# A change to a kernel

A Trainium2 kernel in raw Bass. Each change is traced through the code before it is run; then its result is given, and at the end why.

## The inputs

From the reference program:

~~~python
kernel_name = 'mk_adaln_d4_jaxref_r8_522ac5'
~~~

The reference program's inputs, by name, type and shape:

~~~text
L0_attn_x: float32 [16, 256, 128]
L0_attn_W_in: float32 [128, 512]
L0_attn_b_in: float32 [512]
L0_attn_conv_k: float32 [4, 1, 256]
L0_attn_conv_b: float32 [256]
L0_attn_A_log: float32 [256, 16]
L0_attn_W_xp: float32 [256, 48]
L0_attn_b_xp: float32 [48]
L0_attn_W_dt: float32 [16, 256]
L0_attn_b_dt: float32 [256]
L0_attn_D_ssm: float32 [256]
L0_attn_W_out: float32 [256, 128]
L0_attn_b_out: float32 [128]
L0_ffn_w_gate: float32 [352, 128]
L0_ffn_w_up: float32 [352, 128]
L0_ffn_w_down: float32 [128, 352]
L0_c: float32 [16, 128]
L0_wmod: float32 [128, 768]
L1_attn_Wq: float32 [128, 128]
L1_attn_bq: float32 [128]
L1_attn_Wk: float32 [128, 128]
L1_attn_bk: float32 [128]
L1_attn_Wv: float32 [128, 128]
L1_attn_bv: float32 [128]
L1_attn_Wo: float32 [128, 128]
L1_attn_bo: float32 [128]
L1_attn_lq1: float32 [16, 8]
L1_attn_lk1: float32 [16, 8]
L1_attn_lq2: float32 [16, 8]
L1_attn_lk2: float32 [16, 8]
L1_attn_gn_w: float32 [16, 8]
L1_attn_gn_b: float32 [16, 8]
L1_ffn_Wqkv: float32 [6, 128, 3072]
L1_ffn_q_scale: float32 [6, 64]
L1_ffn_k_scale: float32 [6, 64]
L1_ffn_Wo: float32 [6, 1024, 128]
L1_ffn_ln_g: float32 [6, 128]
L1_ffn_ln_b: float32 [6, 128]
L1_ffn_W1: float32 [6, 128, 682]
L1_ffn_b1: float32 [6, 682]
L1_ffn_W2: float32 [6, 341, 128]
L1_ffn_b2: float32 [6, 128]
L1_c: float32 [16, 128]
L1_wmod: float32 [128, 768]
L2_attn_Wq: float32 [128, 128]
L2_attn_bq: float32 [128]
L2_attn_Wk: float32 [128, 32]
L2_attn_bk: float32 [32]
L2_attn_Wv: float32 [128, 32]
L2_attn_bv: float32 [32]
L2_attn_Wo: float32 [128, 128]
L2_attn_bo: float32 [128]
L2_ffn_router_w: float32 [128, 8]
L2_ffn_router_b: float32 [8]
L2_ffn_routed_w1: float32 [8, 128, 64]
L2_ffn_routed_w3: float32 [8, 128, 64]
L2_ffn_routed_w2: float32 [8, 64, 128]
L2_ffn_shared_w1: float32 [2, 128, 64]
L2_ffn_shared_w3: float32 [2, 128, 64]
L2_ffn_shared_w2: float32 [2, 64, 128]
L2_c: float32 [16, 128]
L2_wmod: float32 [128, 768]
L3_attn_w_q: float32 [1024, 128]
L3_attn_w_k: float32 [1024, 128]
L3_attn_w_v: float32 [1024, 128]
L3_attn_w_o: float32 [128, 1024]
L3_ffn_w1: float32 [512, 128]
L3_ffn_b1: float32 [512]
L3_ffn_w2: float32 [128, 512]
L3_ffn_b2: float32 [128]
L3_c: float32 [16, 128]
L3_wmod: float32 [128, 768]
~~~

## The kernel

This version passes the check below. Parts that the changes do not touch are left out, as marked.

~~~python
import itertools
from contextlib import ExitStack
import numpy as np
import concourse.bass as bass
from concourse import mybir
P = 128
ALU = mybir.AluOpType
ACT = mybir.ActivationFunctionType
AX = mybir.AxisListType
F32 = mybir.dt.float32
BF16 = mybir.dt.bfloat16
I32 = mybir.dt.int32
# ... lines 13 to 32 left out
def open_core(nc, ctx, x_in):
    core = Core()
    core.nc, core.ctx = nc, ctx
    core.B, core.S, core.D = x_in.shape
    def sb(name, shape, dt=F32):
        return ctx.enter_context(nc.sbuf_tensor(name, shape, dt))
    core.x = sb("x", [P, core.B, core.S])
    core.mod = sb("mod", [P, LAYERS, 6, core.B])
    core.ident = sb("ident", [P, P])
    core.mean_w = sb("mean_w", [P, P])
    core.center_w = sb("center_w", [P, P])
    core.eps = sb("eps", [P, 1])
    return core
def stage_load(core, T):
    nc, B, S = core.nc, core.B, core.S
    TT = B * S // P
    with ExitStack() as ctx:
        sg = Signals(nc, ctx, "ld")
        def sb(name, shape, dt=F32):
            return ctx.enter_context(nc.sbuf_tensor(name, shape, dt))
# ... lines 53 to 79 left out
        def _(pool):
            pool.memset(core.ident[:, :], 0.0).then_inc(sg["zero"], 1)
# ... lines 82 to 84 left out
            pool.affine_select(out=core.ident[:, :], in_=core.ident[:, :], compare_op=ALU.not_equal, fill=1.0,
                               base=0, pattern=[[-1, P]], channel_multiplier=1).then_inc(sg["ident"], 1)
            pool.wait_ge(sg["ident"], 1)
            pool.wait_ge(sg["const"], 2)
            pool.tensor_tensor(core.center_w[:, :], core.ident[:, :], core.mean_w[:, :], ALU.subtract).then_inc(sg["const"], 1)
        @block.tensor
        def _(pe):
            pe.wait_ge(sg["ident"], 1)
            pe.wait_ge(sg["x_in"], 16)
            for g in range(groups):
                if g >= 2:
                    pe.wait_ge(sg["x_copied"], g - 1)
                for t in range(4):
                    last = pe.transpose(ps_x[:, g % 2, t, :], xin[:, 4 * g + t, :], core.ident[:, :])
# ... lines 99 to 135 left out
def stage_store(core, out):
    nc, B, S = core.nc, core.B, core.S
    TT = B * S // P
    groups = TT // 4
    with ExitStack() as ctx:
        sg = Signals(nc, ctx, "st")
# ... lines 142 to 147 left out
        def _(pe):
            for g in range(groups):
                if g >= 2:
                    pe.wait_ge(sg["x_copied"], g - 1)
                for t in range(4):
                    c = 4 * g + t
                    last = pe.transpose(ps_x[:, g % 2, t, :], x_flat[:, c * P:(c + 1) * P], core.ident[:, :])
# ... lines 155 to 180 left out
    def __init__(self, core, ctx, sg, layer, shift, scale, buffers=None):
        nc = core.nc
        self.core, self.sg, self.layer, self.shift, self.scale = core, sg, layer, shift, scale
# ... lines 184 to 194 left out
        sg, core = self.sg, self.core
# ... lines 196 to 207 left out
        nc, sg, core = self.core.nc, self.sg, self.core
# ... lines 209 to 224 left out
        nc, sg, core = self.core.nc, self.sg, self.core
# ... lines 226 to 238 left out
    return core.nc.vector.scalar_tensor_tensor(out=xb, in0=tmp, scalar=core.mod[:, layer, gate, bass.ds(b, 1)],
                                               in1=xb, op0=ALU.mult, op1=ALU.add)
# ... lines 241 to 245 left out
class SmallHeads:
    H, DH = 16, 8
    def __init__(self, core, ctx, sg, name, causal, v_cols):
        nc, S = core.nc, core.S
        self.core, self.sg, self.causal, self.v_cols = core, sg, causal, v_cols
        def sb(n, shape, dt=F32):
            return ctx.enter_context(nc.sbuf_tensor(f"{name}_{n}", shape, dt))
# ... lines 253 to 264 left out
        if causal:
            self.identb = sb("identb", [P, P], BF16)
            self.maskf = sb("maskf", [P, P])
            self.mask = sb("mask", [P, P], BF16)
# ... lines 269 to 274 left out
    def pool_consts(self, pool):
        sg, nc = self.sg, self.core.nc
# ... lines 277 to 281 left out
        pool.tensor_copy(self.mask[:, :], self.maskf[:, :]).then_inc(sg["mask"], 1)
        pool.tensor_copy(self.identb[:, :], self.core.ident[:, :]).then_inc(sg["mask"], 1)
    def pe(self, pe, n, j):
        sg, H = self.sg, self.H
        def scores(h):
            g, r = h // 4, 32 * (h % 4)
            wait(pe, sg["exp"], H * n + h - 2)
            for qt in range(2):
                ks = self.keys(qt)
                last = pe.matmul(self.ps_s[:, h % 3, qt, 0:ks], self.q[r:r + 8, j, g, qt * P:(qt + 1) * P],
                                 self.k[r:r + 8, j, g, 0:ks], start=True, stop=not self.causal, tile_position=(r, 0))
                if self.causal:
                    last = pe.matmul(self.ps_s[:, h % 3, qt, ks - P:ks], self.identb[:, :], self.mask[:, :],
                                     start=False, stop=True)
            last.then_inc(sg["scores"], 1)
        def turn(h):
            pe.wait_ge(sg["exp"], H * n + h + 1)
            wait(pe, sg["probT"], H * n + h - 1)
            for qt, kt in self.blocks:
                last = pe.transpose(self.ps_t[:, h % 2, kt, qt * P:(qt + 1) * P],
                                    self.prob[:, h % 3, qt, kt * P:(kt + 1) * P], self.core.ident[:, :])
# ... lines 303 to 321 left out
        nc, sg, H = self.core.nc, self.sg, self.H
# ... lines 323 to 345 left out
        nc, sg, H = self.core.nc, self.sg, self.H
# ... lines 347 to 356 left out
    def dve_out(self, dve, n, j, recip, out):
        nc, sg, H = self.core.nc, self.sg, self.H
# ... lines 359 to 363 left out
        for qt in range(2):
            last = nc.vector.tensor_tensor(out[:, qt, :, :], self.ps_o[:, qt, :, :],
                                           recip[:, :, qt:qt + 1].to_broadcast([P, H, self.DH]), ALU.mult)
        last.then_inc(sg["heads_out"], 1)
def shape_constants(T):
    f32 = np.float32
    out = {}
    S, DH, H = T["L0_attn_x"].shape[1], 8, 16
    freq = np.exp(-(np.arange(0, DH, 2, dtype=f32) / f32(DH)) * np.log(f32(10000.0)))
    angle = (np.arange(S, dtype=f32)[:, None] * freq).astype(f32).astype(np.float64)
    rope = np.zeros((P, 3, S), f32)
    for r in range(4):
        for d in range(DH):
# ... lines 377 to 379 left out
            for to in (d, DH + d):
                rope[32 * r + to, 1], rope[32 * r + to, 2] = cos, sin
        rope[32 * r + 2 * DH, 1] = 1.0
    out["L2_rope"] = rope
    def spread(w, swap, group):
        to = np.zeros(w.shape[:-1] + (4, P), w.dtype)
        for h in range(H):
            src = (h // 4 if group else h) * DH
            for d in range(DH):
                to[..., h // 4, 32 * (h % 4) + d] = w[..., src + (d ^ 1 if swap else d)]
        return to
# ... lines 391 to 394 left out
    same = lambda v: twice(v, v)
    out["L2_w_k"] = np.stack([same(spread(wk, s == 1, True)) for s in range(2)], 1)
    b = np.stack([same(spread(bk, s == 1, True)).T for s in range(2)], 1)
# ... lines 398 to 401 left out
    out["L2_w13"] = np.stack([np.concatenate([pair(T[f"L2_ffn_routed_w{k}"]), pair(T[f"L2_ffn_shared_w{k}"])], 1)
                              for k in (1, 3)], 1)
    rows = lambda w: w.reshape(2, w.shape[0] // 2, -1, P).transpose(1, 0, 2, 3).reshape(-1, P, P)
    w2 = np.concatenate([rows(T["L2_ffn_routed_w2"]), rows(T["L2_ffn_shared_w2"])], 0)
# ... lines 406 to 409 left out
    out["L0_cols"] = np.stack([by_tile(T["L0_attn_" + k]) for k in ("conv_b", "b_dt", "D_ssm")]).transpose(2, 0, 1).copy()
    N2 = 2 * T["L0_attn_A_log"].shape[1]
    out["mamba_sel"] = np.repeat(np.eye(N2, dtype=f32)[:, :, None], P, axis=2)
    DIM, WIN = 64, 32
    half = np.arange(0, DIM, 2, dtype=f32)
    inv_freq = (f32(1.0) / f32(10000.0) ** (half / f32(DIM))).astype(f32)
    tok = np.arange(S, dtype=f32)
    ang = (tok[:, None] * inv_freq[None]).astype(f32).astype(np.float64)
    base = ((half + f32(0.4 * DIM)) / f32(1.4 * DIM)).astype(np.float64)
    zoom = base[None] ** ((tok - S // 2) / (WIN // 2)).astype(np.float64)[:, None]
    rope = np.zeros((S, 2, 2, DIM), np.float64)
    for a, m in enumerate((8.0 * zoom, 1.0 / zoom)):
        c, s = np.cos(ang) * m, np.sin(ang) * m
        rope[:, a, 0] = np.concatenate([c, c], 1)
        rope[:, a, 1] = np.concatenate([-s, s], 1)
    out["L1_rope"] = np.ascontiguousarray((2.0 ** LIFT * rope).reshape(2, P, 2, 2, DIM).transpose(1, 0, 2, 3, 4)).astype(f32)
    i, c = (np.arange(P) % WIN)[:, None], np.arange(2 * WIN)[None]
# ... lines 427 to 433 stand in the diff
    wv = T["L1_ffn_Wqkv"][:, :, 2 * H * DIM:]
    out["L1_wvT"] = np.ascontiguousarray(wv.reshape(wv.shape[0], P, H // 2, P).transpose(0, 3, 2, 1).reshape(wv.shape[0], P, -1))
    FF = T["L1_ffn_W2"].shape[1]
    FT = (FF + P - 1) // P
    LL = qs.shape[0]
    tiles = lambda v: np.pad(v, ((0, 0), (0, FT * P - FF))).reshape(LL, FT, P).transpose(0, 2, 1)
    w2 = np.pad(T["L1_ffn_W2"], ((0, 0), (0, FT * P - FF), (0, 0)))
    out["L1_w2"] = np.ascontiguousarray(w2.reshape(LL, FT, P, P).transpose(0, 2, 1, 3).reshape(LL, P, FT * P))
    out["L1_vecs"] = np.concatenate([np.stack([T["L1_ffn_ln_g"], T["L1_ffn_ln_b"], T["L1_ffn_b2"]], 2),
                                     tiles(T["L1_ffn_b1"][:, :FF]), tiles(T["L1_ffn_b1"][:, FF:])], 2)
    out["L3_w_oT"] = np.ascontiguousarray(T["L3_attn_w_o"].T)
    w = np.zeros((P, 2, 4, P), f32)
    b = np.zeros((P, 2, 4), f32)
# ... lines 447 to 451 left out
    out["L1_cols"] = np.stack([T["L1_attn_bo"], T["L1_attn_gn_w"].reshape(-1), T["L1_attn_gn_b"].reshape(-1)], 1)
    lvec = np.zeros((P, 4, 4, DH), f32)
# ... lines 454 to 459 left out
def stage_binary_ffn(core, T):
    nc, B, S = core.nc, core.B, core.S
# ... lines 462 to 464 left out
    with ExitStack() as ctx:
        sg = Signals(nc, ctx, "bf")
        def sb(name, shape, dt=F32):
            return ctx.enter_context(nc.sbuf_tensor("bf_" + name, shape, dt))
# ... lines 469 to 492 left out
        def _(pe):
            pe.wait_ge(sg["w_bin"], 1)
            for k in range(2):
                for t in range(HT):
                    last = pe.transpose(ps_w[:, k, t, :], raw[:, k, t, :], core.ident[:, :])
# ... lines 498 to 560 left out
class Quantizer:
    STEPS = 11
    def __init__(self, core, sb, sg, name, blocks):
        self.nc, self.sg, self.name = core.nc, sg, name
# ... lines 565 to 572 left out
        nc, sg, name = self.nc, self.sg, self.name
# ... lines 574 to 577 left out
    def pool(self, pool, n):
        sg, name = self.sg, self.name
        pool.wait_ge(sg[name + "_sign"], n + 1)
        pool.wait_ge(sg[name + "_half"], n + 1)
        pool.tensor_tensor(self.sign[:, :, :], self.sign[:, :, :], self.half[:, :, :].to_broadcast([P, self.blocks, 16]),
                           ALU.mult).then_inc(sg[name + "_signed"], 1)
    def dve(self, dve, n, src, dst, read=0):
        nc, sg, name, shape = self.nc, self.sg, self.name, [P, self.blocks, 16]
# ... lines 586 to 598 left out
        done(nc.vector.tensor_tensor(self.mag[:, :, :], self.mag[:, :, :], self.amax[:, :, :].to_broadcast(shape), ALU.mult))
# ... lines 600 to 620 left out
def stage_fp4_ffn(core, T):
    nc, B, S = core.nc, core.B, core.S
    I = T["L0_ffn_w_gate"].shape[0]
# ... lines 624 to 627 left out
    with ExitStack() as ctx:
        sg = Signals(nc, ctx, "fp")
        def sb(name, shape, dt=F32):
            return ctx.enter_context(nc.sbuf_tensor("fp_" + name, shape, dt))
# ... lines 632 to 667 left out
        def run(eng, first, item):
            first()
# ... lines 670 to 675 left out
        def _(pool):
# ... lines 677 to 682 left out
            def first():
# ... lines 684 to 694 left out
            run(pool, first, item)
        @block.tensor
        def _(pe):
            def turn_h(n, j):
                pe.wait_ge(sg["h_fixed"], n + 1)
                wait(pe, sg["h_tok"], n)
                for t in range(2):
                    last = pe.transpose(ps_a[:, t * P:(t + 1) * P], h_fixed[:, j, t * P:(t + 1) * P], core.ident[:, :])
                last.then_inc(sg["h_turned"], 1)
            def turn_weights():
                pe.wait_ge(sg["qw_done"], 1)
                m = 0
                for k in range(2):
                    for t in range(IT):
                        wait(pe, sg["wT"], m - 1)
                        src = wraw[:, (k * IT + t) * DB:(k * IT + t + 1) * DB, :].rearrange(flat)
                        pe.transpose((ps_t, ps_o)[m % 2][:, 0:P], src, core.ident[:, :]).then_inc(sg["w_turned"], 1)
                        m += 1
                for t in range(IT):
                    pe.wait_ge(sg["wT"], m - 1)
                    pe.transpose((ps_t, ps_o)[m % 2][0:rows[t], 0:P], down[:, t * P:t * P + rows[t]], core.ident[:, :]).then_inc(sg["w_turned"], 1)
                    m += 1
                pe.wait_ge(sg["wT"], m)
            def project(n):
                pe.wait_ge(sg["qx_done"], n + 1)
                wait(pe, sg["hqT"], n)
                for t in range(2):
                    last = pe.transpose(ps_b[:, t * P:(t + 1) * P], hq[:, t, :], core.ident[:, :])
# ... lines 723 to 730 left out
            def back(n):
                pe.wait_ge(sg["qh_done"], n + 1)
                for t in range(IT):
                    wait(pe, sg["hidT"], IT * n + t)
                    for k in range(2):
                        last = pe.transpose(ps_t[0:rows[t], k * P:(k + 1) * P], hidq[:, k, t * P:t * P + rows[t]], core.ident[:, :])
# ... lines 737 to 742 left out
            def first():
# ... lines 744 to 756 left out
            run(pe, first, item)
            back(B - 1)
        @block.scalar
        def _(act):
# ... lines 761 to 788 left out
            def first():
# ... lines 790 to 804 left out
            run(act, first, item)
            hidden_turned(B - 1)
        @block.vector
        def _(dve):
# ... lines 809 to 823 left out
            def first():
# ... lines 825 to 841 left out
            run(dve, first, item)
# ... lines 843 to 846 left out
def stage_gqa_attention(core, T):
    nc, B, S = core.nc, core.B, core.S
    H, DH, R, K, TOP = 16, 8, 4, 32, 16
    PAIRS, GROUPS = H // 2 * B, H // R * B
    ITEM = H // 2
    SLOTS = ITEM * (B + 4)
    with ExitStack() as ctx:
        sg = Signals(nc, ctx, "gq")
        def sb(name, shape, dt=F32):
            return ctx.enter_context(nc.sbuf_tensor("gq_" + name, shape, dt))
# ... lines 857 to 868 left out
        mask = sb("mask", [P, S])
# ... lines 870 to 890 left out
        def _(sp):
# ... lines 892 to 897 left out
            sp.dma_start(bv[:, :], T["L2_attn_bv"].rearrange("(a n) -> a n", a=1).to_broadcast([P, 32])).then_inc(sg["w_in"], 16)
# ... lines 899 to 902 left out
        def _(pool):
            pool.memset(v[:, :, :, :, :], 0.0).then_inc(sg["v_zero"], 1)
            pool.memset(mask[:, :], 0.0).then_inc(sg["mask_zero"], 1)
# ... lines 906 to 909 left out
            pool.affine_select(out=mask[:, P:2 * P], in_=mask[:, P:2 * P], compare_op=ALU.is_ge, fill=-1e30,
# ... lines 911 to 935 left out
        def _(pe):
# ... lines 937 to 960 left out
            def scores(p, side, qt):
# ... lines 962 to 971 left out
                last = pe.matmul(ps_s[:, side, qt, 0:keys], q[r:r + K, j, g, qt * P:(qt + 1) * P], k[r:r + K, j, g, 0:keys],
                                 start=True, stop=True, tile_position=(r, 0))
                if qt == 1:
                    last.then_inc(sg["scores"], 1)
            def scores_turned(p, side, kt):
# ... lines 977 to 984 left out
                to = ps_st[:, side, 2 * P * kt:2 * P + P * kt]
                last = pe.matmul(to, k[r:r + K, j, g, kt * P:(kt + 1) * P], q[r:r + K, j, g, kt * P:S],
                                 start=True, stop=True, tile_position=(r, 0))
                if kt == 1:
                    last.then_inc(sg["scores_turned"], 1)
            def turn_max(G):
# ... lines 991 to 993 left out
                for t in range(2):
                    last = pe.transpose(ps_x[:, 0, t * P:(t + 1) * P], nmax[:, G % 2, t, :], core.ident[:, :])
                last.then_inc(sg["max_turned"], 1)
            def weigh(G):
# ... lines 998 to 1002 left out
                for kt in range(2):
                    for r in range(R):
                        last = pe.matmul(ps_o[32 * r:32 * r + 32, 0, kt * P:S], v[:, n % 2, kt, g, :],
                                         prob[:, G % 2, r, 2 * P * kt:2 * P + P * kt],
                                         start=(kt == 0), stop=(kt == 1), tile_position=(0, 32 * r))
                last.then_inc(sg["weighed"], 1)
            def turn_out(G):
# ... lines 1010 to 1013 left out
                for t in range(2):
                    last = pe.transpose(ps_x[:, 1, t * P:(t + 1) * P], o_sb[:, G % 2, t * P:(t + 1) * P], core.ident[:, :])
                last.then_inc(sg["o_turned"], 1)
            def turn_item(n):
                pe.wait_ge(sg["o_tok"], 4 * (n + 1))
                pe.wait_ge(sg["v_in"], min(n + 3, B))
                for t in range(2):
                    last = pe.transpose(ps_i[:, 0, t * P:(t + 1) * P], o_tok[:, n % 2, t, :], core.ident[:, :])
# ... lines 1022 to 1025 left out
            for slot in range(SLOTS):
# ... lines 1027 to 1044 left out
                first, second = due(slot, 3, 1, PAIRS), due(slot, 8, 1, PAIRS)
                for half in range(2):
                    for side in range(2):
                        if first is not None:
                            scores(first, side, half)
# ... lines 1050 to 1100 left out
        def _(dve):
# ... lines 1102 to 1121 left out
            def maxima(p):
# ... lines 1123 to 1128 left out
                for side in range(2):
                    c = 32 * (2 * (p % 2) + side) + TOP
                    for qt in range(2):
                        last = nc.vector.tensor_tensor_reduce(
                            out=masked[:, side, qt, P * (1 - qt):S], in0=ps_s[:, side, qt, 0:P * (qt + 1)], in1=mask[:, P * (1 - qt):S],
# ... lines 1134 to 1139 left out
            def normalise(G):
# ... lines 1141 to 1147 left out
                for t in range(2):
                    last = nc.vector.tensor_tensor(o_tok[:, n % 2, t, 32 * g:32 * g + 32].rearrange("p (r d) -> p r d", r=R),
                                                   turned[:, t, :, 0:DH],
                                                   recip[:, G % 2, t, :].rearrange("p (r a) -> p r a", a=1).to_broadcast([P, R, DH]), ALU.mult)
# ... lines 1152 to 1169 left out
def stage_diff_attention(core, T):
    nc, B, S = core.nc, core.B, core.S
    H, DH, R, K = 16, 8, 4, 32
    PAIRS, GROUPS = H // 2 * B, H // R * B
    ITEM = H // 2
    SLOTS = ITEM * (B + 4)
    with ExitStack() as ctx:
        sg = Signals(nc, ctx, "df")
        def sb(name, shape, dt=F32):
            return ctx.enter_context(nc.sbuf_tensor("df_" + name, shape, dt))
# ... lines 1180 to 1215 left out
        def _(sp):
# ... lines 1217 to 1220 left out
            sp.dma_start(bv[:, :], T["L1_attn_bv"].rearrange("(a n) -> a n", a=1).to_broadcast([P, P])).then_inc(sg["w_in"], 16)
# ... lines 1222 to 1231 left out
        def _(pe):
# ... lines 1233 to 1251 left out
            def scores(p, side, qt):
# ... lines 1253 to 1261 left out
                last = pe.matmul(ps_s[:, side, qt, :], q[r:r + K, j, g, qt * P:(qt + 1) * P], k[r:r + K, j, g, :],
                                 start=True, stop=True, tile_position=(r, 0))
                if qt == 1:
                    last.then_inc(sg["scores"], 1)
            def scores_turned(p, side, kt):
# ... lines 1267 to 1274 left out
                last = pe.matmul(ps_st[:, side, kt, :], k[r:r + K, j, g, kt * P:(kt + 1) * P], q[r:r + K, j, g, :],
                                 start=True, stop=True, tile_position=(r, 0))
                if kt == 1:
                    last.then_inc(sg["scores_turned"], 1)
            def turn_max(G):
# ... lines 1280 to 1282 left out
                for t in range(2):
                    last = pe.transpose(ps_x[:, 0, t * P:(t + 1) * P], nmax[:, G % 2, t, :], core.ident[:, :])
                last.then_inc(sg["max_turned"], 1)
            def weigh(G):
# ... lines 1287 to 1291 left out
                for kt in range(2):
                    for r in range(R):
                        last = pe.matmul(ps_o[32 * r:32 * r + 32, 0, :], v[:, n % 2, kt, R * g + r, :], prob[:, G % 2, r, kt, :],
                                         start=(kt == 0), stop=(kt == 1), tile_position=(0, 32 * r))
                last.then_inc(sg["weighed"], 1)
            def turn_out(G):
# ... lines 1298 to 1301 left out
                for t in range(2):
                    last = pe.transpose(ps_x[:, 1, t * P:(t + 1) * P], o_sb[:, G % 2, t * P:(t + 1) * P], core.ident[:, :])
                last.then_inc(sg["o_turned"], 1)
            def turn_item(n):
                pe.wait_ge(sg["o_tok"], 4 * (n + 1))
                pe.wait_ge(sg["v_in"], min(n + 3, B))
                for t in range(2):
                    last = pe.transpose(ps_i[:, 0, t * P:(t + 1) * P], o_tok[:, n % 2, t, :], core.ident[:, :])
# ... lines 1310 to 1320 left out
            for slot in range(SLOTS):
# ... lines 1322 to 1340 left out
                first, second = due(slot, 3, 1, PAIRS), due(slot, 8, 1, PAIRS)
                for half in range(2):
                    for side in range(2):
                        if first is not None:
                            scores(first, side, half)
# ... lines 1346 to 1413 left out
        def _(dve):
# ... lines 1415 to 1457 left out
            def normalise(G):
# ... lines 1459 to 1465 left out
                for t in range(2):
                    last = nc.vector.tensor_tensor(o_tok[:, n % 2, t, 32 * g:32 * g + 32].rearrange("p (r d) -> p r d", r=R),
                                                   turned[:, t, :, 0:DH],
                                                   recip[:, G % 2, t, :].rearrange("p (r a) -> p r a", a=1).to_broadcast([P, R, DH]), ALU.mult)
# ... lines 1470 to 1504 left out
def stage_causal_attention(core, T):
    nc, B, S = core.nc, core.B, core.S
    OT = T["L3_attn_w_q"].shape[0] // P
    INV = float(OT * P) ** -0.5
    with ExitStack() as ctx:
        sg = Signals(nc, ctx, "ca")
        def sb(name, shape, dt=F32):
            return ctx.enter_context(nc.sbuf_tensor("ca_" + name, shape, dt))
# ... lines 1513 to 1518 left out
        mask = sb("mask", [P, 3, P])
# ... lines 1520 to 1549 left out
        def _(pool):
            pool.memset(mask[:, :, :], 0.0).then_inc(sg["mask0"], 1)
            pool.wait_ge(sg["mask0"], 1)
            for m in (0, 2):
                pool.affine_select(out=mask[:, m, :], in_=mask[:, m, :], compare_op=ALU.is_ge, fill=-1e30,
                                   base=0, pattern=[[-1, P]], channel_multiplier=1).then_inc(sg["mask"], 1)
# ... lines 1556 to 1562 left out
        def _(pe):
# ... lines 1564 to 1575 left out
            def scores(n, j):
                pe.wait_ge(sg["q"], n + 1)
                for t in range(2):
                    last = pe.transpose(ps_m[:, j, 0, t * P:(t + 1) * P], h_fixed[:, j, t * P:(t + 1) * P], core.ident[:, :])
# ... lines 1580 to 1584 left out
            def turn(n, j):
                pe.wait_ge(sg["normed"], n + 1)
                wait(pe, sg["probT"], n - 1)
                for m in range(3):
                    last = pe.transpose(ps_t[:, j, m, :], prob[:, j, m, :], core.ident[:, :])
# ... lines 1590 to 1649 left out
        def _(dve):
# ... lines 1651 to 1654 left out
            dve.wait_ge(sg["mask"], 2)
            def maxima(n, j):
                dve.wait_ge(sg["scores"], n + 1)
                wait(dve, sg["turned"], n - 1)
                nc.vector.scalar_tensor_tensor(out=prob[:, j, :, :].rearrange("p a b -> p (a b)"),
                                               in0=ps_s[:, j, 0:3, :].rearrange("p a b -> p (a b)"), scalar=INV,
                                               in1=mask[:, :, :].rearrange("p a b -> p (a b)"), op0=ALU.mult,
# ... lines 1662 to 1686 left out
def stage_local_transformer(core, T):
    nc, B, S = core.nc, core.B, core.S
    L = T["L1_ffn_Wqkv"].shape[0]
    INNER = T["L1_ffn_Wqkv"].shape[2] // 3
    DH, WIN = 64, 32
# ... lines 1692 to 1694 left out
    WINDOWS = S // WIN
    frows = [min(P, FF - t * P) for t in range(FT)]
    with ExitStack() as ctx:
        sg = Signals(nc, ctx, "lt")
        def sb(name, shape, dt=F32):
            return ctx.enter_context(nc.sbuf_tensor("lt_" + name, shape, dt))
        def psum(name, shape, dt=F32):
            return ctx.enter_context(nc.psum_tensor("lt_" + name, shape, dt))
        z = sb("z", [P, 2, WINDOWS, 8, WIN])
# ... lines 1704 to 1706 left out
        w_qk = sb("w_qk", [P, 2, INNER])
        wvT = sb("wvT", [P, H // 2, P])
        wo = sb("wo", [P, H // 2, P])
        fold = sb("fold", [P, 2, H // 2, P])
        w_1 = sb("w_1", [P, 2 * FF])
        w_2 = sb("w_2", [P, FT, P])
        raw_1 = sb("raw_1", [P, 2 * FF])
        raw_v = sb("raw_v", [P, 3 + 2 * FT])
        b_out = sb("b_out", [P, 1])
        b_up = sb("b_up", [P, 2, FT])
        least = sb("least", [P, 2])
        scales = sb("scales", [P, 2, 2, DH])
        rope = sb("rope", [P, 2, 2, 2, DH])
# ... lines 1720 to 1726 stand in the diff
        norm = sb("norm", [P, 4, H])
        log = sb("log", [P, 4, H])
        rnorm = sb("rnorm", [P, 4, H, 1])
        rot = sb("rot", [P, 2, H, DH])
        qk = sb("qk", [P, 4, H, DH])
        qT = sb("qT", [P, H // 2, S])
        kT = sb("kT", [P, H // 2, WIN + S])
        nmax = sb("nmax", [P, 2, H, 1])
        prob = sb("prob", [P, 2, H, 2 * WIN])
        total = sb("total", [P, 2, H, 1])
        probT = sb("probT", [P, 2, H // 2, P])
        xs2 = sb("xs2", [P, S + 1])
        csq = sb("csq", [P, S])
# ... lines 1740 to 1777 left out
        def _(sp):
            sp.dma_start(rope[:, :, :, :, :], T["L1_rope"]).then_inc(sg["c_in"], 16)
            sp.dma_start(maskf[:, :, 0, :], T["L1_mask"]).then_inc(sg["c_in"], 16)
            def tokens(b, j):
                xb = xs[:, j, :]
                sp.dma_start(xb[0:64, WIN:], y[0:64, bass.ds(b, 1), :].rearrange("p b s -> p (b s)")).then_inc(sg[f"xs{j}"], 16)
                sp.dma_start(xb[64:P, WIN + 1:], y[64:P, bass.ds(b, 1), 0:S - 1].rearrange("p b s -> p (b s)")).then_inc(sg[f"xs{j}"], 16)
# ... lines 1785 to 1790 left out
            def front_weights(l):
# ... lines 1792 to 1794 left out
                sp.dma_start(scales[:, :, :, :].rearrange("p a b d -> p (a b d)"),
                             T["L1_scales"][one, :].to_broadcast([P, 4 * DH])).then_inc(sg["front_in"], 16)
# ... lines 1797 to 1820 left out
                    sp.sem_inc(sg["fetch_step"], 1)
                    sp.wait_ge(sg["w_1"], front.l + 1)
                    sp.sem_inc(sg["fetch_step"], 1)
                    sp.wait_ge(sg["b_up"], front.l + 1)
                    sp.sem_inc(sg["fetch_step"], 1)
                    front_weights(front.l + 1)
                else:
                    sp.wait_ge(sg["y_ffn"], front.n + 2)
                    sp.sem_inc(sg["fetch_step"], 1)
                    tokens(front.b + 1, 1 - front.j)
                other_halves(front)
            def next_layer(l, back, front):
                if back is None:
# ... lines 1834 to 1840 stand in the diff
                    back_weights(0)
                    tokens(1, 1)
                    other_halves(front)
                else:
                    sp.wait_ge(sg["x_turned"], front.n)
                    sp.sem_inc(sg["fetch_step"], 1)
                    sp.wait_ge(sg["y_ffn"], front.n + 2)
                    sp.sem_inc(sg["fetch_step"], 1)
                    tokens(1, 1)
                    other_halves(front)
                    sp.wait_ge(sg["y_ffn"], B + back.n + 1)
                    sp.sem_inc(sg["fetch_step"], 1)
                    back_weights(l)
            run(sp, body, next_layer)
        @block.gpsimd
        def _(pool):
            pool.memset(xs[:, :, :], 0.0).then_inc(sg["zeros"], 1)
            pool.memset(xs2[:, :], 0.0).then_inc(sg["zeros"], 1)
# ... lines 1859 to 1866 stand in the diff
                pool.sem_inc(sg[name], AHEAD * each)
            def rotated(m, u):
                pool.wait_ge(sg["qk_read"], 4 * m.n + u + 1)
                pool.tensor_tensor(qk[:, u, :, :], qk[:, u, :, :], rot[:, u % 2, :, :], ALU.add).then_inc(sg["added"], 1)
            def unit_length(m, u):
                pool.wait_ge(sg["added"], 4 * m.n + u + 1)
                pool.wait_ge(sg["rnorm"], 4 * m.n + u + 1)
                pool.tensor_tensor(qk[:, u, :, :], qk[:, u, :, :], rnorm[:, u, :, :].to_broadcast([P, H, DH]),
                                   ALU.mult).then_inc(sg["qk"], 1)
            def normalize(m, t):
                pool.wait_ge(sg["recip"], 2 * m.n + t + 1)
                pool.tensor_tensor(prob[:, t, :, :], prob[:, t, :, :], total[:, t, :, :].to_broadcast([P, H, 2 * WIN]),
                                   ALU.mult).then_inc(sg["prob"], 1)
# ... lines 1880 to 1885 left out
                    unit_length(front, 0)
                    rotated(front, 2)
                    unit_length(front, 1)
                    unit_length(front, 2)
                    rotated(front, 3)
                    unit_length(front, 3)
                    normalize(front, 0)
            run(pool, body, lambda l, back, front: body(back, front))
        @block.tensor
        def _(pe):
            for name, each in (("qk_proj", 4), ("z_made", 8), ("p_turned", 2), ("attn_out", 1), ("qk_turned", 4), ("f_centered", 1),
                               ("scores", 16), ("f_sumsq", 1), ("f_up", 2), ("x_turned", 1), ("f_down", 1)):
# ... lines 1898 to 1904 stand in the diff
                    pe.wait_ge(sg[f"xs{m.j}"], m.xs_ready)
                    pe.wait_ge(sg["ffn_h"], m.n - 1)
                elif u == 1:
                    pe.wait_ge(sg["y_ffn"], B + m.n - 1)
                c = WIN + P * t
                for k in range(2):
                    last = pe.matmul(AT[u][:, 512 * k:512 * k + 512], xs[:, m.j, c:c + P], w_qk[:, a, 512 * k:512 * k + 512],
                                     start=True, stop=True)
                last.then_inc(sg["qk_proj"], 1)
            def turn_qk(m, u, to):
                pe.wait_ge(sg["qk"], 4 * m.n + u + 1)
                for g in range(H // 2):
                    last = pe.transpose(to[:, P * g:P * g + P], qk[:, u, 2 * g:2 * g + 2, :].rearrange("p a b -> p (a b)"), core.ident[:, :])
                last.then_inc(sg["qk_turned"], 1)
# ... lines 1919 to 1926 stand in the diff
                            r, c = 64 * k, P * t + WIN * w
                            last = pe.matmul(to[WIN * w:WIN * w + WIN, 512 * k + 64 * g:512 * k + 64 * g + 64],
                                             qT[r:r + 64, g, c:c + WIN], kT[r:r + 64, g, c:c + 2 * WIN],
                                             start=False, stop=(g == H // 2 - 1), skip_group_check=True, tile_position=(r, WIN * w))
                            if g == H // 2 - 1:
                                last.then_inc(sg["scores"], 1)
            def turn_x(m, to):
                for i, w in enumerate(EARLY):
                    last = pe.transpose(to[:, P * i:P * i + P], xs[:, m.j, WIN * w:WIN * w + P], core.ident[:, :])
                last.then_inc(sg["x_turned"], 1)
            def turn_p(m, t, to):
                pe.wait_ge(sg["prob"], 2 * m.n + t + 1)
                for i in range(H // 2):
                    last = pe.transpose(to[:, P * i:P * i + P], prob[:, t, 2 * i:2 * i + 2, :].rearrange("p a c -> p (a c)"), core.ident[:, :])
                last.then_inc(sg["p_turned"], 1)
            def weigh(m, i, to):
                t, pair = i // 2, i % 2
                for w in (2 * pair, 2 * pair + 1):
                    for k in range(2):
                        r, c = 64 * k, 512 * k + 256 * (w % 2)
                        copy, i_w = window(4 * t + w, k)
                        last = pe.matmul(to[:, c:c + 256], xw[r:r + 64, copy, i_w, :],
                                         probT[r:r + 64, t, :, WIN * w:WIN * w + WIN], start=True, stop=True, tile_position=(r, 0))
# ... lines 1950 to 1964 left out
            def up(n, k, to):
                for t in range(FT):
                    c = FF * (1 - k) + P * t
                    last = pe.matmul(to[0:frows[t], S * t:S * t + S], w_1[:, c:c + frows[t]], xn[:, :], start=True, stop=True)
# ... lines 1969 to 2043 left out
            def next_layer(l, back, front):
# ... lines 2045 to 2049 left out
                for g in range(H // 2):
                    for k in range(2):
                        r = 64 * k
                        last = pe.matmul((X1, X3)[k][:, P * g:P * g + P], wvT[r:r + 64, g, :], wo[r:r + 64, g, :], start=True, stop=True,
                                         tile_position=(r, 0))
                        if g == H // 2 - 1:
                            last.then_inc(sg["fold_made"], 1)
                pe.wait_ge(sg["raw_in"], 16 * RAW * (l + 1))
                for k in range(2):
                    for t in range(FT):
                        c = FF * k + P * t
                        last = pe.matmul(X0[0:frows[t], 512 + k * FT + t:513 + k * FT + t], raw_1[:, c:c + frows[t]], raw_v[:, 1:2], start=True, stop=True)
                last.then_inc(sg["b_made"], 1)
                pe.wait_ge(sg["b_up"], l + 1)
                pe.wait_ge(sg["folded"], 2 * (l + 1))
            run(pe, body, next_layer)
        @block.scalar
        def _(act):
            for name, each in (("square", 4), ("floor", 4), ("rnorm", 4), ("ln_norm", 4), ("qkT", 4), ("exp", 2), ("pT", 2), ("xw", 1), ("z", 4),
# ... lines 2069 to 2075 stand in the diff
                nc.scalar.activation(sq[:, u % 2, :], AT[u], ACT.Square).then_inc(sg["square"], 1)
            def inverse_norm(m, u):
                act.wait_ge(sg["sumsq"], 4 * m.n + u + 1)
                act.wait_ge(sg["rnorm"], 4 * m.n + u - 3)
                nc.scalar.activation(log[:, u, :], norm[:, u, :], ACT.Relu, bias=least[:, 0:1]).then_inc(sg["floor"], 1)
                act.wait_ge(sg["floor"], 4 * m.n + u + 1)
                nc.scalar.activation(log[:, u, :], log[:, u, :], ACT.Ln, scale=4.0 ** LIFT, bias=least[:, 1:2]).then_inc(sg["ln_norm"], 1)
                act.wait_ge(sg["ln_norm"], 4 * m.n + u + 1)
                act.wait_ge(sg["qk"], 4 * m.n + u - 3)
                nc.scalar.activation(rnorm[:, u, :, 0], log[:, u, :], ACT.Exp, scale=-0.5).then_inc(sg["rnorm"], 1)
            def turned_qk(m, u, src):
                a, t = UNITS[u]
                act.wait_ge(sg["qk_turned"], 4 * m.n + u + 1)
                act.wait_ge(sg["scores"], 16 * m.n)
                dst = kT[:, :, WIN + P * t:WIN + P * t + P] if a else qT[:, :, P * t:P * t + P]
# ... lines 2091 to 2178 left out
        def _(dve):
# ... lines 2180 to 2185 left out
            def rotate(m, u):
# ... lines 2187 to 2191 left out
                nc.vector.tensor_tensor(qk[:, u, :, :], src, table[:, t, a, 0, :, :].to_broadcast([P, H, DH]), ALU.mult)
                dve.wait_ge(sg["added"], 4 * m.n + u - 1)
                for k in range(2):
                    last = nc.vector.tensor_tensor(rot[:, u % 2, :, HD * k:HD * k + HD], src[:, :, HD * (1 - k):HD * (1 - k) + HD],
                                                   table[:, t, a, 1, :, HD * k:HD * k + HD].to_broadcast([P, H, HD]), ALU.mult)
# ... lines 2197 to 2201 left out
            def softmax(m, t, src):
# ... lines 2203 to 2207 left out
                nc.vector.tensor_tensor(prob[:, t, :, :], s, nmax[:, t, :, :].to_broadcast([P, H, 2 * WIN]), ALU.subtract).then_inc(sg["s_read"], 1)
# ... lines 2209 to 2290 left out
def stage_mamba(core, T):
    nc, B, S = core.nc, core.B, core.S
# ... lines 2293 to 2298 left out
    ROW_C, ROW_DT = 32, 64
    assert CT == 2 and N <= ROW_C and R <= ROW_C
    with ExitStack() as ctx:
        sg = Signals(nc, ctx, "mb")
        def sb(name, shape, dt=F32):
            return ctx.enter_context(nc.sbuf_tensor("mb_" + name, shape, dt))
# ... lines 2305 to 2318 left out
        one = sb("one", [P, 1])
# ... lines 2320 to 2339 left out
        halves = decay[:, :, :, :, :].rearrange("p j t k s -> p j t (k s)")
# ... lines 2341 to 2344 left out
        def run(eng, ahead, here, phase, back):
            def item(n, j, more=True):
                first = isinstance(n, int) and n == 0
                for g in range(G):
# ... lines 2349 to 2353 left out
                    if not first:
# ... lines 2355 to 2366 left out
        def _(sp):
# ... lines 2368 to 2388 left out
            def phase(n, j, g):
                if g == 4:
# ... lines 2391 to 2397 left out
                    for name, low, high in (("b_soon", 0, SOON), ("b_late", SOON, N)):
                        sp.dma_start(bs[:, j, 0, low:high, :].rearrange("p n s -> p (n s)"),
                                     rows[j:j + 1, S * low:S * high].to_broadcast([P, S * (high - low)])).then_inc(sg[name], 16)
            run(sp, idle, idle, phase, idle)
        @block.gpsimd
        def _(pool):
# ... lines 2404 to 2408 left out
            for t in range(CT):
                for k in range(TAPS):
                    pool.tensor_tensor(taps[:, k, t, :], core.ident[:, :], kern[:, k, t:t + 1].to_broadcast([P, P]), ALU.mult)
                last = pool.tensor_tensor(skip[:, t, :], core.ident[:, :], cols[:, 2, t:t + 1].to_broadcast([P, P]), ALU.mult)
            last.then_inc(sg["diagonals"], 1)
            def ahead(n, j, g):
# ... lines 2415 to 2419 left out
                pool.tensor_tensor(drive[:, g % 2, :, :, :], u[:, j, :, :, :].to_broadcast([P, CT, 2, S]),
                                   bs[:, j, :, 2 * g:2 * g + 2, :].to_broadcast([P, CT, 2, S]), ALU.mult).then_inc(sg["drive"], 1)
# ... lines 2422 to 2431 left out
        def _(pe):
# ... lines 2433 to 2437 left out
            def spread(n, j, g):
# ... lines 2439 to 2441 left out
                for k in range(2):
                    last = pe.matmul(ps_n[:, 0, k, :], sel[ROW_C:, 2 * g + k, :], bcd[ROW_C:ROW_C + N, j, :], start=True, stop=True,
                                     tile_position=(ROW_C, 0))
                last.then_inc(sg["c_spread"], 1)
            def summed(n, j, g):
# ... lines 2447 to 2449 left out
                for k in range(2):
                    last = pe.matmul(ps_y[:, :], core.ident[:, :], read[:, g % 2, :, k, :], start=(g == 0 and k == 0),
# ... lines 2452 to 2462 left out
            def phase(n, j, g):
# ... lines 2464 to 2488 left out
                if g == 4:
                    pe.wait_ge(sg["bcd"], n + 1)
                    for t in range(CT):
                        last = pe.matmul(ps_a[:, t, :], w_dt[ROW_DT:, t, :], bcd[ROW_DT:, j, :], start=True, stop=True,
                                         tile_position=(ROW_DT, 0))
# ... lines 2494 to 2564 left out
        def _(dve):
# ... lines 2566 to 2571 left out
            def here(n, j, g):
# ... lines 2573 to 2582 left out
                nc.vector.tensor_tensor(read[:, g % 2, :, :, :], state[:, g % 2, :, :, :],
                                        ps_n[:, :, :, :].to_broadcast([P, CT, 2, S]), ALU.mult).then_inc(sg["read"], 1)
# ... lines 2585 to 2609 left out
def stage_moe(core, T):
    nc, B, S = core.nc, core.B, core.S
    E = T["L2_ffn_router_w"].shape[1]
    PAIRS = E // 2 + 1
# ... lines 2614 to 2616 left out
    with ExitStack() as ctx:
        sg = Signals(nc, ctx, "mo")
        def sb(name, shape, dt=F32):
            return ctx.enter_context(nc.sbuf_tensor("mo_" + name, shape, dt))
# ... lines 2621 to 2656 left out
        def _(sp):
            sp.dma_start(wr[:, :], T["L2_ffn_router_w"]).then_inc(sg["w_in"], 16)
            sp.dma_start(br[:, 0, :], T["L2_ffn_router_b"].rearrange("(a n) -> a n", a=1).to_broadcast([P, E])).then_inc(sg["w_in"], 16)
# ... lines 2660 to 2662 left out
            for i in range(items):
# ... lines 2664 to 2668 left out
                for k in range(2):
                    sp.dma_start(gate_b[64 * k:64 * k + 64, i % 3, :, :].rearrange("p e w -> p (e w)"),
                                 rows[i:i + 1, k * GATED * W:(k + 1) * GATED * W].to_broadcast([64, GATED * W])).then_inc(sg[f"gates{i % 3}"], 16)
        @block.tensor
        def _(pe):
# ... lines 2674 to 2686 left out
            def turn(i):
# ... lines 2688 to 2691 left out
                for t in range(W // P):
                    last = pe.transpose(ps_r[0:E, i % 2, t * P:(t + 1) * P], gate[:, i // EACH, (i % EACH) * (W // P) + t, :], core.ident[:, :])
# ... lines 2694 to 2753 left out
        def _(dve):
            ln.dve(dve)
            dve.wait_ge(sg["w_in"], 16 * LOADS)
            def maxima(g):
                dve.wait_ge(sg["logits"], g + 1)
                ps = ps_r[:, g % 2, 0:TT * E].rearrange("p (t e) -> p t e", e=E)
                nc.vector.tensor_tensor(logit[:, g, :, :], ps, br[:, :, :].to_broadcast([P, TT, E]), ALU.add).then_inc(sg["logit_read"], 1)
# ... lines 2761 to 2763 left out
                nc.vector.tensor_tensor(gate[:, g, :, :], logit[:, g, :, :], top[:, g, 0, :, :].to_broadcast([P, TT, E]),
                                        ALU.subtract).then_inc(sg["shifted"], 1)
            def choose(g):
# ... lines 2767 to 2775 left out
                for k, src in enumerate((logit, rest)):
# ... lines 2777 to 2779 left out
                    after(done(nc.vector.tensor_tensor(cand[:, g, :, :], src[:, g, :, :], top[:, g, k, :, :].to_broadcast([P, TT, E]), ALU.is_equal)))
                    yield
                    after(done(nc.vector.tensor_tensor(cand[:, g, :, :], cand[:, g, :, :], rank[:, :, :].to_broadcast([P, TT, E]), ALU.mult)))
# ... lines 2783 to 2785 left out
                    after(done(nc.vector.tensor_tensor(best[:, g, k, :, :], cand[:, g, :, :], ctop[:, g, :, :].to_broadcast([P, TT, E]), ALU.is_equal)))
# ... lines 2787 to 2801 left out
                nc.vector.tensor_tensor(gate[:, g, :, :], gate[:, g, :, :], gsum[:, g, :, :].to_broadcast([P, TT, E]), ALU.mult).then_inc(sg["gate"], 1)
# ... lines 2803 to 2834 left out
        core = open_core(nc, ctx, T["L0_attn_x"])
# ... lines 2836 to 2853 left out
~~~

## The check

Each version is built for the chip and then run in the instruction-level simulator with its race detector on. The run must end, and the outputs must be finite and agree with the reference within bounds. A version can fail by a data race, a semaphore race, a deadlock, NaN or inf, wrong values, a read of memory that it has not written, or a refusal by the build. The simulator fills memory that was never written with NaN and refuses most reads of bytes that still belong to an earlier tile. The race detector takes semaphore waits and drains, with what follows from them, as order. Queue order serves between TensorE's matmuls and transposes, except in the row-tile case below; on another engine it does not order a compute instruction's write after an earlier compute instruction's read, whatever the distance. It also counts as data races, when nothing orders them, two engines on one PSUM bank and 32-partition quadrant, reads included; two matmuls from different row tiles of one tiling mode into one bank and quadrant; and two Pool instructions in which different Q7 cores both read or both write the same 16 partitions, the cores being counted from each operand's start partition. A wait on an engine's compute instruction covers its earlier compute instructions. Most reads of SBUF or PSUM bytes last written under another tensor's name are refused, padding included.

## Change 1, to the kernel above

~~~diff
--- before.py
+++ after.py
@@ -427,7 +427,8 @@
     seen = (c >= i) & (c <= i + WIN)
     mask = np.where(seen, 0.0, -1e30).astype(f32)
     start = np.where(seen & ~((np.arange(P)[:, None] < WIN) & (c < WIN)), 0.0, -1e30).astype(f32)
-    out["L1_mask"] = np.stack([start, mask], 1)
+    halves = [start[WIN:2 * WIN], start[0:WIN]] * 2, [mask[WIN:2 * WIN], mask[0:WIN]] * 2
+    out["L1_mask"] = np.stack([np.concatenate(h, 0) for h in halves], 1)
     qs, ks = T["L1_ffn_q_scale"], T["L1_ffn_k_scale"]
     swap = lambda v: np.concatenate([v[:, DIM // 2:], v[:, :DIM // 2]], 1)
     out["L1_scales"] = np.concatenate([qs, swap(qs), ks, swap(ks)], 1)
@@ -1720,7 +1721,7 @@
         table = sb("table", [P, 2, 2, 2, 1, DH])
         maskf = sb("maskf", [P, 2, 1, 2 * WIN])
         mask = sb("mask", [P, 2, H // 2, 2 * WIN], BF16)
-        identb = sb("identb", [P, P], BF16)
+        place = sb("place", [P, P], BF16)
         xs = sb("xs", [P, 2, WIN + S])
         xw = sb("xw", [P, 2, WINDOWS // 2, P])
         sq = sb("sq", [P, 2, INNER])
@@ -1834,7 +1835,7 @@
                     sp.sem_inc(sg["xs0"], 32)
                     sp.sem_inc(sg["xs1"], 32)
                     sp.sem_inc(sg["xw_moved"], 32 * AHEAD)
-                    sp.wait_ge(sg["zeros"], 8)
+                    sp.wait_ge(sg["zeros"], 12)
                     sp.wait_ge(sg["h"], B // 2)
                     tokens(0, 0)
                     front_weights(0)
@@ -1859,8 +1860,16 @@
             pool.memset(least[:, 0:1], -LEAST).then_inc(sg["zeros"], 1)
             pool.memset(least[:, 1:2], LEAST * 4.0 ** LIFT).then_inc(sg["zeros"], 1)
             pool.memset(kT[:, :, :], 0.0).then_inc(sg["zeros"], 1)
+            pool.memset(place[:, :], 0.0).then_inc(sg["zeros"], 1)
             pool.wait_ge(sg["c_in"], 32)
-            pool.tensor_copy(identb[:, :], core.ident[:, :]).then_inc(sg["zeros"], 1)
+            pool.wait_ge(sg["zeros"], 6)
+            def ident_at(r):
+                return core.ident[r:r + WIN, r:r + WIN].rearrange("p (w i) -> p w i", w=1)
+            for r in range(0, P, WIN):
+                first, last = (0, 1) if r % 64 else (1, 4)
+                pool.tensor_copy(place[r:r + WIN, WIN * first:WIN * last].rearrange("p (w i) -> p w i", i=WIN),
+                                 ident_at(r).to_broadcast([WIN, last - first, WIN])).then_inc(sg["zeros"], 1)
+            pool.wait_ge(sg["zeros"], 10)
             for t in range(2):
                 pool.tensor_copy(mask[:, t, :, :], maskf[:, t, :, :].to_broadcast([P, H // 2, 2 * WIN])).then_inc(sg["zeros"], 1)
             for name, each in (("added", 4), ("qk", 4), ("prob", 2)):
@@ -1898,7 +1907,7 @@
                 pe.sem_inc(sg[name], AHEAD * each)
             ln.pe(pe)
             pe.wait_ge(sg["ln_normed"], B // 2)
-            pe.wait_ge(sg["zeros"], 8)
+            pe.wait_ge(sg["zeros"], 12)
             def project(m, u):
                 a, t = UNITS[u]
                 if u == 0:
@@ -1919,8 +1928,9 @@
             def scores(m, t, to):
                 pe.wait_ge(sg["qkT"], 4 * m.n + 2 * t + 2)
                 for k in range(2):
-                    pe.matmul(to[:, 512 * k:512 * k + 512], identb[:, :], mask[:, t, :, :].rearrange("p h c -> p (h c)"),
-                              start=True, stop=False, skip_group_check=True)
+                    r = 64 * k
+                    pe.matmul(to[:, 512 * k:512 * k + 512], place[r:r + 64, :], mask[r:r + 64, t, :, :].rearrange("p h c -> p (h c)"),
+                              start=True, stop=False, skip_group_check=True, tile_position=(r, 0))
                 for g in range(H // 2):
                     for w in range(4):
                         for k in range(2):
@@ -2069,7 +2079,7 @@
                                ("f_square", 1), ("f_log", 1), ("f_var", 1), ("gelu", 1)):
                 act.sem_inc(sg[name], AHEAD * each)
             ln.act(act)
-            act.wait_ge(sg["zeros"], 8)
+            act.wait_ge(sg["zeros"], 12)
             def square(m, u):
                 act.wait_ge(sg["qk_proj"], 4 * m.n + u + 1)
                 act.wait_ge(sg["sumsq"], 4 * m.n + u - 1)
~~~

### Trace

1. The hunks, in order.
   - `shape_constants`: `L1_mask` is rebuilt from 32-row pieces of `start` and `mask`.
   - SBUF: `identb` [P, P] BF16 becomes `place` [P, P] BF16.
   - SP: `sp.wait_ge(sg["zeros"], 8)` becomes 12.
   - Pool: adds a memset of `place`, a wait for 6, four copies from `core.ident` and a wait for 10. The `identb` copy goes.
   - PE: its wait becomes 12. In `scores`, each mask matmul takes 64 rows at `tile_position=(r, 0)`.
   - ACT: its wait becomes 12.

2. Shape of the constant. `halves = [..] * 2, [..] * 2` parses as a tuple of two lists, each holding four arrays of 32 by 64. Concatenation gives [128, 64], and the stack on axis 1 gives [128, 2, 64] in float32. That matches the old shape and `maskf[:, :, 0, :]`, so the DMA is unchanged. In `[:, 0]`, rows 0-31 are `start[32:64]`, rows 32-63 are `start[0:32]`, and rows 64-127 repeat the pair. In `[:, 1]` both pieces are the same pattern, because `i` is `np.arange(P) % WIN`.

3. Contents of `place`, loop by hand.
   - r=0: `r % 64` is 0, so (first, last) = (1, 4). Columns 32 to 128 of rows 0-31 take three copies of a 32 by 32 identity.
   - r=32: (0, 1). Columns 0 to 32 of rows 32-63 take one identity.
   - r=64 repeats the first case on rows 64-95, and r=96 the second on rows 96-127.

   `core.ident[r:r + WIN, r:r + WIN]` is a diagonal block, hence an identity. The other columns hold the memset's 0.0, so no byte that PE reads is unwritten.

4. Does the product equal the old mask? For k=0 the output row p = 32w+i is the sum over rows 0-63 of `place[row, p] * mask[row, ...]`.
   - w=0: only row 32+i is nonzero, giving `start[i]` for t=0, which blocks c < 32.
   - w=1, 2, 3: only row i, giving `start[32 + i]`, which is plain `seen`.

   The old matmul put `start[p]` in row p, and rows 32 and up of `start` depend only on p % 32, so the values agree. For t=1 all rows are `mask[i]`. For k=1, rows 64-127 repeat both tables. Zero times -1e30 is a finite zero. The values match.

5. Semaphore `zeros`. The printed Pool increments are `xs`, `xs2`, `least` twice and `kT`: five. The old code added one for `identb` and two for `mask`, which gives the old 8. Now `place` makes 6, and `pool.wait_ge(sg["zeros"], 6)` is met by exactly the instructions ahead of it. Four copies make 10 and two mask copies make 12. Every printed increment comes from Pool, and each Pool threshold equals everything issued so far, so no alternative set of increments can meet it. SP, PE and ACT wait for 12, the total. Whether DVE waits on `zeros` stands in lines left out.

6. Can the new Pool waits hang? `pool.wait_ge(sg["c_in"], 32)` depends on two SP DMAs issued at the top of SP's block, ahead of its `zeros` wait. The waits for 6 and 10 need only earlier Pool instructions. There is no cycle.

7. Q7 core hazard. The memset of `place` starts at partition 0, whereas the copy at r=32 starts at partition 32. With cores counted from the operand's start, partitions 32-47 belong to core 2 in the memset and core 0 in the copy, both writing. The Trainium skill's GPSIMD page says consecutive Pool instructions are no barrier between cores and asks for a wait on the producer's semaphore. Is one present? The wait for 6 stands between them and covers every earlier Pool instruction. The four copies touch disjoint partition ranges 0-31, 32-63, 64-95 and 96-127, for reads of `core.ident` as well as writes. The next full-range instruction is `pool.tensor_copy(mask...)`, whose core 2 touches 32-47 again; `pool.wait_ge(sg["zeros"], 10)` separates it. Both sides are closed.

8. Legality of the copies. Source and destination start at the same partition, a multiple of 32, with 32 partitions. The source is [32, 1, 32] broadcast to [32, 3, 32] or [32, 1, 32], a middle-axis broadcast of size 1. The destination slice of 96 or 32 columns splits as (w, 32). Both operands are in SBUF, with fp32 in and bf16 out.

9. Legality of the new matmuls. The stationary operand is `place[r:r + 64, :]`, K=64 and M=128. The moving operand is `mask[r:r + 64, t]`, 8 x 64 = 512 columns. Both start at partition 0 or 64, agreeing with `tile_position=(r, 0)`. The output is 128 partitions from 0, one 2 KiB bank of fp32. `weigh` has the same geometry with its 64-row, 128-column stationary operand.

10. Is there a PSUM conflict across row tiles? Mask k writes `to[:, 512 * k:512 * k + 512]`: row tile 0 to the first bank, row tile 64 to the second. The two may overlap in time but in different banks. The scores that follow use `r, c = 64 * k, ...` and write columns from `512 * k`, again at row r. So each bank receives its mask and all its score matmuls from one row tile, where queue order serves. The old full-row mask is gone, so no 128-row tile is mixed in.

11. Accumulation bits. `start=True` on each mask covers all four quadrants of its bank, clears the bits, then sets all 512 columns. The scores with `start=False` therefore add. Bank 1's start does not clear bank 0, since the PSUM page gives the zero region as one bank.

12. Could an earlier user of those banks in another row tile meet the new masks? The fold in `next_layer` writes `X1` from row 0 and `X3` from row 64 over both banks each, while the masks go to `X2`. PE then executes `pe.wait_ge(sg["folded"], 2 * (l + 1))`, which orders later matmuls after the fold was consumed. `turn_p` waits for `prob`, which follows the softmax read of the scores of the same `t`; which bank it writes stands in lines left out. `weigh` uses banks by 512k with row 64k, the same pairing. The bank handover waits in the item body are left out; the masks keep their place in the stream.

13. First read of `place` and `mask`: PE's wait for 12 follows all copies. Space is unchanged, because `place` has the size of `identb`. All three printed uses of `identb` are replaced; further uses would be in lines left out.

14. Weighing. No fault was found. The riskiest new access is the Pool copy at a shifted start partition over memset bytes, closed by `pool.wait_ge(sg["zeros"], 6)` and, afterwards, by the wait for 10. The next riskiest is the split mask matmul, closed by row 64k always going to bank k. The forecast is that the version passes.

Verdict before the run: it passes the check (chance of passing: 88 in 100).

### Result

The version passed the check. It also gave the right result on a Trainium2 chip.

## Why change 1 passed

A near version failed with a data race:

~~~text
RaceCondition: Serialization hazard (Pool instruction with Q7 core 0 reading SBUF partitions 32-47 then Pool instruction with Q7 core 2 reading SBUF partitions 32-47): the earlier instruction is Pool instruction #229 and engine Pool is only synchronized with Pool instructions through #227 when the current instruction issues; two Q7 cores both reading, or both writing, the same 16 SBUF partitions at the same time can corrupt data and hang the Pool engine (seen on trn2 hardware). Make the Pool engine wait for the earlier instruction's completion before it issues the current one.
Earlier instruction:
[cut]
~~~

From that version to this one:

~~~diff
--- before.py
+++ after.py
@@ -1870,4 +1870,5 @@
                 pool.tensor_copy(place[r:r + WIN, WIN * first:WIN * last].rearrange("p (w i) -> p w i", i=WIN),
                                  ident_at(r).to_broadcast([WIN, last - first, WIN])).then_inc(sg["zeros"], 1)
+            pool.wait_ge(sg["zeros"], 10)
             for t in range(2):
                 pool.tensor_copy(mask[:, t, :, :], maskf[:, t, :, :].to_broadcast([P, H // 2, 2 * WIN])).then_inc(sg["zeros"], 1)
~~~

The easiest place to break is the run of Pool instructions that build `place` and then `mask`. The loop's copies start at partitions 0, 32, 64 and 96, while the memset before them and the mask copies after them start at 0. The settled rule is that Q7 cores are counted from the operand's start partition. The copy at `r = 32` therefore serves partitions 32-47 with core 0, and a full-height instruction serves them with core 2.

The check, the message and the Trainium skill's GPSIMD page agree that Pool queue order does not keep those cores apart; a wait on completion is needed.

The near version lacked only `pool.wait_ge(sg["zeros"], 10)`. Its message reports core 0 reading partitions 32-47 in instruction #229, then core 2 reading them, with Pool synchronized only through #227. The pair is likely the `r = 32` copy, reading `core.ident`, and the first `pool.tensor_copy(mask[:, t, :, :], ...)`, reading `maskf`. These are different tensors on the same partitions, so no data dependence is needed.

In this version six increments precede the loop and four come from it, so 10 is reached only when all four copies are complete. `pool.wait_ge(sg["zeros"], 6)` guards the other side, where memset and copies both write `place`; removing it is not run.

The trace in hindsight. The forecast was right. Step 7 decided it: it counts the cores from the start partition, finds core 0 against core 2 on partitions 32-47, and places the waits for 6 and 10 on either side. The near run confirms the second boundary through the reads. Step 12 rested partly on left-out lines: the increments of `folded` and the bank handover waits in the item body are not printed. Steps 5 and 13 left open a DVE wait on `zeros` and further uses of `identb`. The pass settles that none of these made this version fail the check.

To carry over. When full-height Pool instructions are mixed with Pool copies starting at other partitions, count the Q7 cores from each operand's start, for reads as well as writes and across different tensors. Then find a completion wait at both the entry to and the exit from the shifted copies.
